# A change to a kernel

A Trainium2 kernel in raw Bass. Each change is traced through the code before it is run; then its result is given, and at the end why.

## The inputs

The reference program's inputs, by name, type and shape:

~~~text
x: float32 [2, 256, 64, 64]
L0_conv_w_qkv: float32 [768, 256]
L0_conv_w_proj: float32 [256, 256]
L1_conv_g_w: float32 [256, 256]
L1_conv_g_b: float32 [256]
L1_conv_theta_w: float32 [64, 64]
L1_conv_theta_b: float32 [64]
L1_conv_phi_w: float32 [64, 192]
L1_conv_phi_b: float32 [64]
L1_conv_W_w: float32 [256, 256]
L1_conv_W_b: float32 [256]
L1_conv_bn_gamma: float32 [256]
L1_conv_bn_beta: float32 [256]
L1_conv_bn_mean: float32 [256]
L1_conv_bn_var: float32 [256]
~~~

## The kernel

This version passes the check below. Parts that the changes do not touch are left out, as marked.

~~~python
from contextlib import ExitStack
import concourse.bass as bass
from concourse import mybir
ALU = mybir.AluOpType
ACT = mybir.ActivationFunctionType
AX = mybir.AxisListType
F32 = mybir.dt.float32
F16 = mybir.dt.float16
BF16 = mybir.dt.bfloat16
I32 = mybir.dt.int32
B, C, H, W = 2, 256, 64, 64
N = H * W
CT = C // 128
HEADS, D = 8, 32
G = 4
NG = HEADS // G
CH = 512
NC = N // CH
JT = N // 128
CM = C // 4
M = N // 4
MT = M // 128
LP = G * CH // 128
EPS = 1e-5
QS = 16.0
MW = 1024.0
MW1 = 256.0
SCORE1 = 1.0 / (QS * QS)
PS = 1024.0
WS = 256.0
# ... lines 31 to 52 stand in the diff
    with ExitStack() as root:
        used = {}
        def unique(name):
            used[name] = used.get(name, 0) + 1
            return name if used[name] == 1 else f"{name}_{used[name]}"
        def sb(ctx, name, shape, dt=F32):
            return ctx.enter_context(nc.sbuf_tensor(unique(name), shape, dt))
        def sem(ctx, name):
            return ctx.enter_context(nc.semaphore(unique(name)))
        scores6 = root.enter_context(nc.psum_tensor("scores6", [128, 6 * CH], F32))
        bank = [scores6[:, i * 3 * CH:(i + 1) * 3 * CH] for i in range(2)]
        buf = [scores6[:, i * 2 * CH:(i + 1) * 2 * CH] for i in range(NBUF)]
        psOL = root.enter_context(nc.psum_tensor("psOL", [128, 2 * CH], F32))
        psO, psL = psOL[:, 0:CH], psOL[:, CH:2 * CH]
        def slot(i):
            return scores6[:, (i % 6) * CH:(i % 6 + 1) * CH]
        wq_sb = sb(root, "wq_sb", [128, CT, 3 * C])
        wp_sb = sb(root, "wp_sb", [128, CT, C])
        cw = [sb(root, f"cw_{n}", [128, CT, CM + CM + C], F16) for n in ("hi", "lo")]
        col = sb(root, "col", [128, CT, 8])
        tb_sb = sb(root, "tb_sb", [CM, 2])
        sA = sb(root, "sA", [128, CT, 4])
        epsc = sb(root, "epsc", [128, 1])
        ident = sb(root, "ident", [128, 128])
        ones = sb(root, "ones", [128, D])
        X = sb(root, "X", [128, CT, N])
        O = sb(root, "O", [128, CT, N])
        heads = sb(root, "heads", [128, 128], BF16)
        safe = sb(root, "safe", [1, NG], I32)
        L = sb(root, "L", [128, CH])
        Ls = sb(root, "Ls", [128, NG, NC, LP])
        def end_phase(ctx, sems):
            with nc.Block() as block:
                @block.gpsimd
                def _(pool):
                    for s in sems[0::5]:
                        pool.sem_clear(s)
                @block.vector
                def _(dve):
                    for s in sems[1::5]:
                        dve.sem_clear(s)
                @block.scalar
                def _(act):
                    for s in sems[2::5]:
                        act.sem_clear(s)
                @block.tensor
                def _(pe):
                    for s in sems[3::5]:
                        pe.sem_clear(s)
                @block.sync
                def _(sp):
                    for s in sems[4::5]:
                        sp.sem_clear(s)
        with ExitStack() as ctx:
# ... lines 107 to 122 left out
            with nc.Block() as block:
                @block.sync
                def _(sp):
                    for dst, src in loads:
                        sp.dma_start(dst, src).then_inc(s_w, 16)
                    sp.wait_ge(s_zero, 2)
                    for dst, src in small:
                        sp.dma_start(dst, src).then_inc(s_w, 16)
                    sp.wait_ge(s_w, 16 * (len(loads) + len(small)))
                @block.gpsimd
                def _(pool):
                    nc.gpsimd.memset(ident[:], 0.0).then_inc(s_id, 1)
                    pool.wait_ge(s_id, 1)
                    nc.gpsimd.affine_select(out=ident[:], in_=ident[:], compare_op=ALU.not_equal, fill=1.0,
                                            base=0, pattern=[[-1, 128]], channel_multiplier=1).then_inc(s_id, 1)
                    pool.wait_ge(s_id, 2)
                @block.vector
                def _(dve):
                    nc.vector.memset(cw32[:, :, 0:CM], 0.0).then_inc(s_zero, 1)
                    nc.vector.memset(pw_sb[:, 0, :], 0.0).then_inc(s_zero, 1)
                    nc.vector.memset(ones[:], 1.0)
                    nc.vector.memset(heads[:], 0.0).then_inc(s_hd, 1)
                    dve.wait_ge(s_hd, 1)
                    for h in range(G):
                        last = nc.vector.memset(heads[h * D:(h + 1) * D, h * D:(h + 1) * D], 1.0)
                    last.then_inc(s_hd, 1)
# ... lines 149 to 154 left out
                    nc.vector.tensor_scalar(sA[:, :, 0], col[:, :, 5], EPS, None, ALU.add).then_inc(s_bn, 1)
                    dve.wait_ge(s_bn, 1)
                    nc.vector.reciprocal(sA[:, :, 1], sA[:, :, 0]).then_inc(s_bn, 1)
# ... lines 158 to 163 left out
                    nc.vector.tensor_tensor(sA[:, :, 2], col[:, :, 7], col[:, :, 3], ALU.add).then_inc(s_bn, 1)
# ... lines 165 to 167 left out
                def _(act):
                    act.wait_ge(s_w, 16 * (len(loads) + len(small)))
                    nc.scalar.activation(cw[0][:], cw32[:], ACT.Copy, scale=WS).then_inc(s_cw, 1)
                    act.wait_ge(s_bn, 2)
                    nc.scalar.activation(sA[:, :, 0], sA[:, :, 1], ACT.Sqrt).then_inc(s_sq, 1)
            end_phase(ctx, [s_cw, s_w, s_zero, s_id, s_sq, s_bn, s_hd])
        def layer0(b):
            with ExitStack() as ctx:
                Q = sb(ctx, "Q", [128, 2, N], F16)
                K = sb(ctx, "K", [128, 2, N], F16)
                V = sb(ctx, "V", [128, JT, G * D])
# ... lines 179 to 183 left out
                for g in range(NG):
                    with ExitStack() as c2:
# ... lines 186 to 196 left out
                        with nc.Block() as block:
                            @block.tensor
                            def _(pe):
                                def norms(u):
# ... lines 201 to 203 left out
                                    nc.tensor.matmul((psO, psL)[u % 2], heads[:], sq[u % 2][:], start=True, stop=True
                                                     ).then_inc(s_nm, 1)
                                for u in range(NU):
                                    k, c = divmod(u, NC)
# ... lines 208 to 211 left out
                                    for t in range(CT):
                                        w = wq_sb[:, t, k * C + g * 128:k * C + (g + 1) * 128]
                                        last = nc.tensor.matmul(slot(u), w, X[:, t, c * CH:(c + 1) * CH],
                                                                start=(t == 0), stop=(t == CT - 1))
                                    last.then_inc(s_mm, 1)
                                    if u >= 2:
                                        norms(u - 2)
                                for q in range(JT // 4):
# ... lines 220 to 223 left out
                                    for r in range(4):
                                        j = 4 * q + r
                                        for t in range(CT):
                                            last = nc.tensor.matmul(
# ... lines 228 to 230 left out
                                    last.then_inc(s_vm, 1)
# ... lines 232 to 237 left out
                            def _(act):
                                for u in range(NU):
                                    k, c = divmod(u, NC)
                                    cs = slice(c * CH, (c + 1) * CH)
                                    act.wait_ge(s_mm, u + 1)
                                    nc.scalar.activation(QK[k][:, 0, cs], slot(u), ACT.Copy, scale=QS).then_inc(s_hi, 1)
                                    if u >= 2:
                                        act.wait_ge(s_nm, u - 1)
                                    act.wait_ge(s_hi, u + 1)
                                    nc.scalar.activation(sq[u % 2][:], QK[k][:, 0, cs], ACT.Square).then_inc(s_sq, 1)
                                for q in range(1, JT // 4, 2):
                                    act.wait_ge(s_vm, q + 1)
                                    act.wait_ge(s_ve, q)
                                    nc.scalar.copy(V[:, 4 * q:4 * q + 4, :].rearrange("p j n -> p (j n)"), slot(NU + q)
                                                   ).then_inc(s_ve, 1)
                            @block.vector
                            def _(dve):
                                def largest(u):
                                    dve.wait_ge(s_nm, u + 1)
                                    nc.vector.tensor_reduce(nmax[:, u:u + 1], (psO, psL)[u % 2], AX.X, ALU.max).then_inc(s_nx, 1)
                                for u in range(NU):
                                    k, c = divmod(u, NC)
                                    cs = slice(c * CH, (c + 1) * CH)
                                    dve.wait_ge(s_hi, u + 1)
                                    nc.vector.scalar_tensor_tensor(
                                        out=QK[k][:, 1, cs], in0=slot(u), scalar=QS, in1=QK[k][:, 0, cs],
                                        op0=ALU.mult, op1=ALU.subtract).then_inc(s_ev, 1)
                                    if u >= 2:
                                        largest(u - 2)
                                largest(NU - 2)
                                largest(NU - 1)
                                dve.wait_ge(s_nx, NU)
                                nc.vector.tensor_reduce(bound[:, 0:2], nmax[:].rearrange("p (k c) -> p k c", k=2),
                                                        AX.X, ALU.max).then_inc(s_b, 1)
                                dve.wait_ge(s_b, 1)
                                nc.vector.tensor_tensor(bound[:, 2:3], bound[:, 0:1], bound[:, 1:2], ALU.mult
                                                        ).then_inc(s_b, 1)
                                dve.wait_ge(s_nm, NU + 1)
                                nc.vector.tensor_reduce(bound[0:1, 3:4], psO[0:1, 0:128], AX.X, ALU.max).then_inc(s_b, 1)
                                dve.wait_ge(s_b, 3)
                                nc.vector.tensor_scalar(safe[:, g:g + 1], bound[0:1, 3:4], (LIMIT / SCORE) ** 2, None, ALU.is_le
                                                        ).then_inc(s_b, 1)
                                for q in range(0, JT // 4, 2):
                                    dve.wait_ge(s_vm, q + 1)
                                    if q:
                                        dve.wait_ge(s_ve, q)
                                    nc.vector.tensor_copy(V[:, 4 * q:4 * q + 4, :].rearrange("p j n -> p (j n)"), slot(NU + q)
                                                          ).then_inc(s_ve, 1)
                                dve.wait_ge(s_b, 4)
                            @block.sync
                            def _(sp):
                                if g == 0:
                                    for c in range(NC):
                                        sp.dma_start(X[:, :, c * CH:(c + 1) * CH], x_v[b, :, :, c * CH:(c + 1) * CH]
                                                     ).then_inc(s_x[c], 16)
                                if g:
                                    sp.dma_start(Ls[:, g - 1, NC - 1, :], L[0:128:D, :]).then_inc(s_st, 16)
                                    sp.wait_ge(s_st, 16)
# ... lines 296 to 306 stand in the diff
                        s_out = sem(c2, "s_out")
                        s_inv = sem(c2, "s_inv")
                        s_r = sem(c2, "s_ri")
                        with nc.Block() as block:
                            @block.tensor
                            def _(pe):
                                def scores(c, j):
                                    cs = slice(c * CH, (c + 1) * CH)
                                    for n, (kp, qp) in enumerate(TERMS):
                                        for h in range(G):
                                            rows = slice(h * D, (h + 1) * D)
                                            dst = buf[(2 * (c * JT + j) + h // 2) % NBUF]
                                            last = nc.tensor.matmul(dst[:, (h % 2) * CH:(h % 2 + 1) * CH],
                                                                    K[rows, kp, j * 128:(j + 1) * 128],
                                                                    Q[rows, qp, cs], start=(n == 0), stop=(n == 2))
                                    last.then_inc(s_ready, 1)
# ... lines 323 to 349 stand in the diff
                                        pe.wait_ge(s_exp, 2 * n - 1)
                                    scores(0, n)
                                for n in range(NC * JT + max(ACC_AFTER) - JT + 1):
                                    c, i = divmod(n, JT)
                                    if n + LAG < NC * JT:
                                        pe.wait_ge(s_exp, 2 * (n + LAG) - 1)
# ... lines 356 to 374 stand in the diff
                                            output_out(c - 1)
# ... lines 376 to 393 stand in the diff
                                output_out(NC - 1)
# ... lines 395 to 439 stand in the diff
                        Kst = sb(c2, "Kst", [128, N], F16)
                        Pg = sb(c2, "Pg", [128, 2, CH])
                        rec = sb(c2, "rec", [128, CH])
                        mp = sb(c2, "mp", [128, JT, 2])
                        mcol = sb(c2, "mcol", [128, JT])
                        mrow = sb(c2, "mrow", [JT, 128], F16)
                        one = sb(c2, "one", [128, JT])
                        s_st = sem(c2, "s_gst")
                        s_set = sem(c2, "s_gset")
                        s_s = sem(c2, "s_gs")
                        s_m = sem(c2, "s_gm")
                        s_t = sem(c2, "s_gt")
                        s_p = sem(c2, "s_gp")
                        s_o = sem(c2, "s_go")
                        s_rec = sem(c2, "s_grec")
                        for h in range(G):
                            rows = slice(h * D, (h + 1) * D)
                            with nc.Block() as block:
                                @block.gpsimd
                                def _(pool):
                                    pool.sem_inc(s_m, 1)
                                @block.vector
                                def _(dve):
                                    nc.vector.memset(Qst[96:128, :], 0.0)
                                    nc.vector.memset(Kst[96:128, :], 0.0).then_inc(s_set, 1)
                                    dve.wait_ge(s_set, 1)
                                    nc.vector.memset(Kst[96:97, :], MW)
                                    nc.vector.memset(L[:], 1.0)
                                    nc.vector.memset(Ls[:, g, NC - 1, :], 1.0)
                                    nc.vector.memset(one[:], 1.0).then_inc(s_set, 1)
                                    with dve.Fori(0, JT) as it:
                                        for k in range(2):
                                            dve.wait_ge(s_s, it * 2 + k + 1)
                                            nc.vector.tensor_reduce(mp[:, bass.ds(it, 1), k], scores6[:, 0:4 * CH],
                                                                    AX.X, ALU.max).then_inc(s_m, 1)
                                    dve.wait_ge(s_m, 2 * JT + 1)
                                    nc.vector.tensor_reduce(mcol[:, :], mp[:], AX.X, ALU.max).then_inc(s_t, 1)
                                @block.tensor
                                def _(pe):
                                    pe.wait_ge(s_set, 2)
                                    pe.wait_ge(s_st, 16 * 7)
                                    with pe.Fori(0, JT) as it:
                                        for k in range(2):
                                            pe.wait_ge(s_m, it * 2 + k + 1)
                                            for c in range(4):
                                                last = nc.tensor.matmul(
                                                    scores6[:, c * CH:(c + 1) * CH], Qst[0:96, bass.ds(it * 128, 128)],
                                                    Kst[0:96, (4 * k + c) * CH:(4 * k + c + 1) * CH], start=True, stop=True)
                                            last.then_inc(s_s, 1)
                                    pe.wait_ge(s_t, 1)
                                    nc.tensor.transpose(psL[0:JT, 0:128], mcol[:, :], ident[:, :]).then_inc(s_t, 1)
                                @block.scalar
                                def _(act):
                                    act.wait_ge(s_t, 2)
                                    nc.scalar.mul(mrow[:, :], psL[0:JT, 0:128], -1.0 / MW).then_inc(s_t, 1)
                                @block.sync
                                def _(sp):
                                    for dst, parts in ((Qst, ((Q, 0), (Q, 1), (Q, 0))), (Kst, ((K, 0), (K, 0), (K, 1)))):
                                        for r, (src, part) in enumerate(parts):
                                            sp.dma_start(dst[r * D:(r + 1) * D, :], src[rows, part, :]).then_inc(s_st, 16)
                                    sp.wait_ge(s_set, 2)
                                    sp.dma_start(r_dram[b, g * G + h, :].rearrange("(p n) -> p n", p=128), one[:]
                                                 ).then_inc(s_st, 16)
                                    sp.wait_ge(s_t, 3)
                                    sp.dma_start(Qst[96:97, :], mrow[:, :]).then_inc(s_st, 16)
                                    sp.wait_ge(s_st, 16 * 8)
                            end_phase(c2, [s_st, s_set, s_s, s_m, s_t])
                            with nc.Block() as block:
                                @block.gpsimd
                                def _(pool):
                                    pool.sem_inc(s_t, 2)
                                    pool.sem_inc(s_p, 2)
                                @block.tensor
                                def _(pe):
                                    with pe.Fori(0, NC) as c:
                                        for j in range(JT):
                                            pe.wait_ge(s_p, c * JT + j + 1)
                                            nc.tensor.matmul(scores6[:, (j % 2) * CH:(j % 2 + 1) * CH],
                                                             Kst[:, j * 128:(j + 1) * 128],
                                                             Qst[:, bass.ds(c * CH, CH)], start=True, stop=True
# ... lines 520 to 523 left out
                                            nc.tensor.matmul(psO[rows, :], V[:, j, rows], Pg[:, j % 2, :],
                                                             start=(j == 0), stop=(j == JT - 1))
                                            nc.tensor.matmul(psL[rows, :], ones[:], Pg[:, j % 2, :],
                                                             start=(j == 0), stop=(j == JT - 1)).then_inc(s_t, 1)
                                @block.scalar
                                def _(act):
                                    with act.Fori(0, NC) as c:
                                        for j in range(JT):
                                            act.wait_ge(s_s, c * JT + j + 1)
                                            act.wait_ge(s_t, c * JT + j + 1)
                                            nc.scalar.activation(Pg[:, j % 2, :], scores6[:, (j % 2) * CH:(j % 2 + 1) * CH],
                                                                 ACT.Exp, scale=SCORE).then_inc(s_p, 1)
                                @block.vector
                                def _(dve):
                                    dve.sem_inc(s_o, 1)
                                    with dve.Fori(0, NC) as c:
                                        dve.wait_ge(s_t, (c + 1) * JT + 2)
                                        nc.vector.reciprocal(rec[rows, :], psL[rows, :]).then_inc(s_rec, 1)
                                        dve.wait_ge(s_rec, c + 1)
                                        nc.vector.tensor_tensor(O[rows, g, bass.ds(c * CH, CH)], psO[rows, :], rec[rows, :],
                                                                ALU.mult).then_inc(s_o, 1)
                                    dve.wait_ge(s_o, NC + 1)
                            end_phase(c2, [s_s, s_t, s_p, s_o, s_rec])
        def layer1(b):
            with ExitStack() as ctx:
# ... lines 549 to 557 left out
                with ExitStack() as c2:
# ... lines 559 to 562 left out
                    with nc.Block() as block:
                        @block.sync
                        def _(sp):
                            def spread(c):
                                cs = slice(c * CH, (c + 1) * CH)
                                for g in range(NG):
                                    sp.dma_start(R[:, g, cs], r_dram[b, g * G:(g + 1) * G, cs].unsqueeze(1)
                                                 .broadcast_to([G, D, CH])).then_inc(s_rc[c], 16)
                            sp.dma_start(Ls[:, NG - 1, NC - 1, :], L[0:128:D, :]).then_inc(s_l, 16)
# ... lines 572 to 574 left out
                            for g in range(NG):
                                sp.dma_start(r_dram[b, g * G:(g + 1) * G, N - CH:N], Ls[:, g, NC - 1, :]
# ... lines 577 to 584 left out
                        def _(dve):
# ... lines 586 to 590 left out
                            def low(u):
                                c, t = divmod(u, CT)
# ... lines 593 to 599 left out
                            nc.vector.reciprocal(Ls[:, :, NC - 1, :], Ls[:, :, NC - 1, :]).then_inc(s_rec, 1)
                            for u in range(NC * CT):
                                c, t = divmod(u, CT)
# ... lines 603 to 606 left out
                                nc.vector.tensor_tensor(X[:, t, cs], X[:, t, cs], slot(u), ALU.add
# ... lines 608 to 613 left out
                        def _(act):
                            for u in range(NC * CT):
                                c, t = divmod(u, CT)
                                act.wait_ge(s_ev, u + 1)
                                nc.scalar.activation(Yh[:, t, c * CH:(c + 1) * CH], X[:, t, c * CH:(c + 1) * CH],
                                                     ACT.Copy, scale=QS).then_inc(s_yh, 1)
                        @block.tensor
                        def _(pe):
                            for u in range(NC * CT):
                                c, t = divmod(u, CT)
                                pe.wait_ge(s_norm, c + 1)
                                if u >= 6:
                                    pe.wait_ge(s_ev, u - 5)
                                for k in range(CT):
                                    last = nc.tensor.matmul(slot(u), wp_sb[:, k, t * 128:(t + 1) * 128],
                                                            O[:, k, c * CH:(c + 1) * CH],
                                                            start=(k == 0), stop=(k == CT - 1))
                                last.then_inc(s_mm, 1)
                    end_phase(c2, [s_rec, s_ww, s_yh, s_yl, s_mm, s_ev, s_l, s_norm] + s_rc)
                TA = sb(ctx, "TA", [128, N], F16)
                TB = sb(ctx, "TB", [128, N], F16)
                PA = sb(ctx, "PA", [128, M], F16)
                PB = sb(ctx, "PB", [128, M], F16)
# ... lines 637 to 639 left out
                with ExitStack() as c2:
# ... lines 641 to 649 left out
                    UN = 4
                    with nc.Block() as block:
                        @block.gpsimd
                        def _(pool):
                            nc.gpsimd.memset(TB[CM:128, :].bitcast(F32), 0.0).then_inc(s_pad, 1)
                            nc.gpsimd.memset(PB[CM:128, :].bitcast(F32), 0.0).then_inc(s_pad, 1)
                            pool.wait_ge(s_pad, 2)
                            nc.gpsimd.memset(PB[CM:CM + 1, :], MW1).then_inc(s_pad, 1)
                            pool.wait_ge(s_pad, 3)
                        @block.tensor
                        def _(pe):
                            for u in range(UN * NC):
                                c, k = divmod(u, UN)
# ... lines 663 to 668 left out
                                for n, (w, y) in enumerate(terms):
                                    last = nc.tensor.matmul(slot(u)[0:o1 - o0, :], w, y,
                                                            start=(n == 0), stop=(n == len(terms) - 1))
                                last.then_inc(s_mm, 1)
                            for m in range(MT):
                                pe.wait_ge(s_ev, max(UN * NC + m - 5, UN * (m * 128 * NC // M + 1)))
                                for t in range(CT):
                                    last = nc.tensor.matmul(slot(UN * NC + m)[:, 0:C], Gp[:, t, m * 128:(m + 1) * 128],
                                                            ww_sb[:, t, :], start=(t == 0), stop=(t == CT - 1))
                                last.then_inc(s_mm, 1)
                        @block.scalar
                        def _(act):
                            for c in range(NC):
                                act.wait_ge(s_ev, UN * c + 1)
                                nc.scalar.activation(TA[0:CM, c * CH:(c + 1) * CH], th[:, c % 2, :], ACT.Copy,
                                                     scale=QS).then_inc(s_hi, 1)
                            act.wait_ge(s_ev, UN * NC)
                            nc.scalar.activation(PA[0:CM, :], ph[:], ACT.Copy, scale=QS).then_inc(s_hi, 1)
                            for m in range(MT):
                                act.wait_ge(s_mm, UN * NC + m + 1)
                                nc.scalar.activation(GTh[:, m, :], slot(UN * NC + m)[:, 0:C], ACT.Copy, scale=QS).then_inc(s_gh, 1)
                        @block.vector
                        def _(dve):
                            pools = 0
                            for u in range(UN * NC):
                                c, k = divmod(u, UN)
                                cs = slice(c * CH, (c + 1) * CH)
                                dve.wait_ge(s_mm, u + 1)
                                if k == 0:
                                    nc.vector.tensor_scalar(th[:, c % 2, :], slot(u)[0:CM, :],
                                                            YS, tb_sb[:, 0:1], ALU.mult, ALU.add).then_inc(s_ev, 1)
# ... lines 700 to 710 left out
                                nc.vector.tensor_scalar(dst, tmp, YS, bias, ALU.mult, ALU.add).then_inc(s_ev, 1)
# ... lines 712 to 727 left out
                        def _(sp):
                            sp.wait_ge(s_hi, NC)
                            sp.dma_start(TB[0:CM, :], TA[0:CM, :]).then_inc(s_cp, 16)
                            sp.wait_ge(s_hi, NC + 1)
                            sp.dma_start(PA[CM:128, :], PA[0:CM, :]).then_inc(s_cp, 16)
                            sp.wait_ge(s_cp, 32)
                    end_phase(c2, [s_pad, s_pool, s_mm, s_ev, s_hi, s_lo, s_gh, s_cp])
                with ExitStack() as c2:
# ... lines 736 to 768 left out
                    buf4 = buf + [psOL[:, :]]
                    HALF = JT // 2
                    TURN = HALF + 2
                    with nc.Block() as block:
                        @block.gpsimd
                        def _(pool):
                            for i in range(JT):
                                pool.wait_ge(s_mx, i + 1)
                                nc.gpsimd.tensor_scalar(m16[:, i:i + 1], mx[:, i:i + 1], -SCORE1, None, ALU.mult
                                                        ).then_inc(s_m16, 1)
                                pool.wait_ge(s_m16, i + 1)
                                nc.gpsimd.tensor_copy(stat[:, 0, i:i + 1], m16[:, i:i + 1]).then_inc(s_mb, 1)
                        @block.tensor
                        def _(pe):
                            for i in range(JT):
# ... lines 784 to 791 left out
                                for k in range(M // CH):
                                    ks = slice(k * CH, (k + 1) * CH)
                                    nc.tensor.matmul(buf4[i % 4][:, ks], TA[:, its], PA[:, ks], start=True, stop=False)
                                    last = nc.tensor.matmul(buf4[i % 4][:, ks], TB[:, its], PB[:, ks],
                                                            start=False, stop=True)
                                last.then_inc(s_s0, 1)
                            def scores(c, p, k):
                                o = NE * p + k
                                for r in range(SZ[k]):
                                    m = slice((3 * k + r) * 128, (3 * k + r + 1) * 128)
                                    dst = bank[o % 2][:, r * CH:(r + 1) * CH]
                                    nc.tensor.matmul(dst, PA[:, m], TA[:, bass.ds(c * CH, CH)], start=True, stop=False)
                                    last = nc.tensor.matmul(dst, PB[:, m], TB[:, bass.ds(c * CH, CH)],
                                                            start=False, stop=True)
                                last.then_inc(s_s, 1)
                            def output(c, p, t):
# ... lines 808 to 810 left out
                                for k in range(NE):
                                    pe.wait_ge(s_l, (c + 2) * NE + k + 1)
                                    for m in range(3 * k, 3 * k + SZ[k]):
                                        for w, v in ((GTh, Ph), (GTl, Ph), (GTh, Pl)):
                                            last = nc.tensor.matmul(psOL[:, t * CH:(t + 1) * CH], w[:, m, ts],
                                                                    v[:, p, m, :], start=(n == 0), stop=(n == 3 * MT - 1))
                                            n += 1
                                last.then_inc(s_y, 1)
# ... lines 819 to 831 left out
                            nc.tensor.transpose(psL[0:HALF, 0:128], stat[:, 0, HALF:JT], ident[:, :]).then_inc(s_tr, 1)
# ... lines 833 to 839 left out
                            with pe.Fori(0, NC // 2 - 1) as i:
# ... lines 841 to 844 left out
                        def _(act):
# ... lines 846 to 869 left out
                            with act.Fori(0, NC // 2) as i:
# ... lines 871 to 873 left out
                        def _(dve):
                            dve.sem_inc(s_l, 2 * NE)
                            dve.sem_inc(s_y, 4)
                            dve.sem_inc(s_yf, 2)
                            dve.sem_inc(s_st, 16)
# ... lines 879 to 882 left out
                            nc.vector.reciprocal(stat[:, 1, :], l1[:]).then_inc(s_n, 1)
                            dve.wait_ge(s_tr, 2)
                            nc.vector.tensor_copy(m16T[:, 1, :], psL[0:HALF, 0:128]).then_inc(s_t, 1)
# ... lines 886 to 894 left out
                            def results(c):
                                ns = bass.ds(c * CH, CH)
                                for t in range(CT):
# ... lines 898 to 903 left out
                                    nc.vector.scalar_tensor_tensor(
                                        out=res[:, t, :], in0=z[:, t, :], scalar=sA[:, t, 2:3],
                                        in1=X[:, t, ns], op0=ALU.add, op1=ALU.add).then_inc(s_res, 1)
# ... lines 907 to 910 left out
                            with dve.Fori(0, NC // 2 - 1) as i:
# ... lines 912 to 917 left out
                        def _(sp):
# ... lines 919 to 928 left out
                            with sp.Fori(0, NC) as c:
                                for t in range(CT):
                                    sp.wait_ge(s_res, c * 2 + t + 1)
                                    sp.dma_start(out_v[b, :, t, bass.ds(c * CH, CH)], res[:, t, :]).then_inc(s_st, 16)
                            sp.wait_ge(s_st, 16 * (CT * NC + 1))
                    end_phase(c2, [s_s0, s_mx, s_m16, s_mb, s_e0, s_n, s_tr, s_t, s_row, s_r1, s_s, s_e, s_h, s_l, s_y, s_yf,
                                   s_res, s_st])
        with nc.Fori(0, B) as b:
# ... lines 937 to 961 left out
~~~

## The check

Each version is built for the chip and then run in the instruction-level simulator with its race detector on. The run must end, and the outputs must be finite and agree with the reference within bounds. A version can fail by a data race, a semaphore race, a deadlock, NaN or inf, wrong values, a read of memory that it has not written, or a refusal by the build. The simulator fills memory that was never written with NaN and refuses most reads of bytes that still belong to an earlier tile. The race detector takes semaphore waits and drains, with what follows from them, as order. Queue order serves between TensorE's matmuls and transposes, except in the row-tile case below; on another engine it does not order a compute instruction's write after an earlier compute instruction's read, whatever the distance. It also counts as data races, when nothing orders them, two engines on one PSUM bank and 32-partition quadrant, reads included; two matmuls from different row tiles of one tiling mode into one bank and quadrant; and two Pool instructions in which different Q7 cores both read or both write the same 16 partitions, the cores being counted from each operand's start partition. A wait on an engine's compute instruction covers its earlier compute instructions. Most reads of SBUF or PSUM bytes last written under another tensor's name are refused, padding included.

## Change 1, to the kernel above

~~~diff
--- before.py
+++ after.py
@@ -31,22 +31,22 @@
 YS = 1.0 / (QS * WS)
 LIMIT = 60.0
 SCORE = 1.0 / (QS * QS * float(D) ** 0.5)
-RING = 4
+RING = 6
 NBUF = 3
 LAG = 2
-SUM_PE = [7, 15, 23, 31]
-SUM_V = [j for j in range(JT) if j not in SUM_PE]
+SUM_D = [4, 9, 14, 19, 23, 27]
+SUM_V = [j for j in range(JT) if j not in SUM_D]
 def adds_through(j):
     k = sum(1 for t in SUM_V if t <= j)
     return 1 if k <= 2 else 2 if k <= 4 else k - 2
 ADDS = adds_through(JT - 1)
 def sum_of(n):
-    return n % 2 if n < 2 else (n + ADDS) % 2
-NSUM = len(SUM_PE) + 2
-ACC_AFTER = [JT + 1, JT + 2]
+    return n % 2
+FLUSH = [2, 0, 1]
+ACC_AFTER = [JT, JT + 1, JT + 2]
 O_AT, L_AT = 3, 9
 TERMS = [(0, 0), (0, 1), (1, 0)]
-assert SUM_V[:4] == [0, 1, 2, 3] and JT % RING == 0
+assert SUM_V[:4] == [0, 1, 2, 3] and ADDS % 2 == 0
 def conv_seq(nc, x, wqkv, wproj, gw, tw, pw, ww, vectors, biases, out, r_dram, r1_dram):
     x_v = x.rearrange("b (t p) n -> b p t n", p=128)
     out_v = out.rearrange("b (t p) n -> b p t n", p=128)
@@ -296,11 +296,12 @@
                         end_phase(c2, s_x + [s_mm, s_ev, s_hi, s_st, s_sq, s_nm, s_nx, s_vm, s_ve, s_b])
                     with ExitStack() as c2:
                         P = sb(c2, "P", [128, RING * G, CH])
-                        acc = sb(c2, "acc", [128, 2, G, CH])
+                        acc = sb(c2, "acc", [128, 3, G, CH])
                         s_ready = sem(c2, "s_ready")
                         s_exp = sem(c2, "s_exp")
                         s_pv = sem(c2, "s_pv")
                         s_add = sem(c2, "s_add")
+                        s_dma = sem(c2, "s_dma")
                         s_sum = sem(c2, "s_sum")
                         s_o_free = sem(c2, "s_o_free")
                         s_l_free = sem(c2, "s_l_free")
@@ -323,27 +324,25 @@
                                 def values(c, j, waits):
                                     if waits:
                                         pe.wait_ge(s_exp, c * 2 * JT + 2 * j + 2)
-                                    if j == 0:
-                                        pe.wait_ge(s_o_free, c + 1)
+                                    if j == 0 and c:
+                                        pe.wait_ge(s_o_free, c)
+                                    r = (c * JT + j) % RING * G
                                     for h in range(G):
                                         last = nc.tensor.matmul(psO[h * D:(h + 1) * D, :],
-                                                                V[:, j, h * D:(h + 1) * D],
-                                                                P[:, (j % RING) * G + h, :],
+                                                                V[:, j, h * D:(h + 1) * D], P[:, r + h, :],
                                                                 start=(j == 0), stop=(j == JT - 1))
                                     last.then_inc(s_pv, 1)
-                                def direct_sums(c, j):
-                                    if j == SUM_PE[0]:
-                                        pe.wait_ge(s_l_free, c + 1)
-                                    for h in range(G):
-                                        last = nc.tensor.matmul(psL[h * D:(h + 1) * D, :], ones[:],
-                                                                P[:, (j % RING) * G + h, :],
-                                                                start=(j == SUM_PE[0]), stop=False)
-                                    last.then_inc(s_sum, 1)
-                                def flush(c, k):
-                                    pe.wait_ge(s_add, (c + 2) * ADDS - 1 + k)
+                                def flush(c, i):
+                                    k = FLUSH[i]
+                                    if i == 0 and c:
+                                        pe.wait_ge(s_l_free, c)
+                                    if k == 2:
+                                        pe.wait_ge(s_dma, 16 * len(SUM_D) * (c + 1))
+                                    else:
+                                        pe.wait_ge(s_add, (c + 1) * ADDS - 1 + k)
                                     for h in range(G):
                                         last = nc.tensor.matmul(psL[h * D:(h + 1) * D, :], ones[:], acc[:, k, h, :],
-                                                                start=False, stop=(k == 1))
+                                                                start=(i == 0), stop=(i == len(FLUSH) - 1))
                                     last.then_inc(s_sum, 1)
                                 for n in range(LAG):
                                     if n:
@@ -356,19 +355,25 @@
                                         scores(*divmod(n + LAG, JT))
                                     if n < NC * JT:
                                         values(c, i, n + LAG >= NC * JT)
-                                        if i in SUM_PE:
-                                            direct_sums(c, i)
                                     if n >= JT and i + JT in ACC_AFTER:
                                         flush(c - 1, ACC_AFTER.index(i + JT))
                             @block.scalar
                             def _(act):
                                 def output_out(c):
-                                    act.wait_ge(s_pv, RING + (c + 1) * JT)
+                                    act.wait_ge(s_pv, (c + 1) * JT)
                                     nc.scalar.copy(O[:, g, c * CH:(c + 1) * CH], psO).then_inc(s_o_free, 1)
                                 def sums_out(c):
-                                    act.wait_ge(s_sum, (c + 2) * NSUM)
-                                    act.wait_ge(s_out, 16 * (c + 1))
+                                    act.wait_ge(s_sum, (c + 1) * len(FLUSH))
+                                    if c:
+                                        act.wait_ge(s_out, 16 * c)
                                     nc.scalar.copy(L[:], psL).then_inc(s_l_free, 1)
+                                def slot_free(m):
+                                    c, j = divmod(m, JT)
+                                    act.wait_ge(s_pv, m + 1)
+                                    if j in SUM_D:
+                                        act.wait_ge(s_dma, 16 * (c * len(SUM_D) + SUM_D.index(j) + 1))
+                                    else:
+                                        act.wait_ge(s_add, c * ADDS + adds_through(j))
                                 def chunk(c):
                                     for o in range(2 * JT):
                                         if o == O_AT and c:
@@ -376,18 +381,12 @@
                                         if o == L_AT and c:
                                             sums_out(c - 1)
                                         j, pair = divmod(o, 2)
-                                        act.wait_ge(s_ready, c * JT + j + 1)
-                                        if pair == 0:
-                                            act.wait_ge(s_pv, c * JT + j + 1)
-                                            before = (j - RING) % JT
-                                            if before in SUM_PE:
-                                                act.wait_ge(s_sum, (c + (j >= RING)) * NSUM + SUM_PE.index(before) + 1)
-                                            if j >= RING:
-                                                act.wait_ge(s_add, (c + 1) * ADDS + adds_through(j - RING))
-                                            else:
-                                                act.wait_ge(s_add, c * ADDS + adds_through(j - RING + JT))
-                                        r = (j % RING) * G + 2 * pair
-                                        s3 = buf[(2 * JT * c + o) % NBUF].rearrange("p (u n) -> p u n", n=CH)
+                                        n = c * JT + j
+                                        act.wait_ge(s_ready, n + 1)
+                                        if pair == 0 and n >= RING:
+                                            slot_free(n - RING)
+                                        r = n % RING * G + 2 * pair
+                                        s3 = buf[(2 * n + pair) % NBUF].rearrange("p (u n) -> p u n", n=CH)
                                         nc.scalar.activation(P[:, r:r + 2, :], s3, ACT.Exp, scale=SCORE).then_inc(s_exp, 1)
                                 for c in range(NC):
                                     chunk(c)
@@ -395,45 +394,57 @@
                                 sums_out(NC - 1)
                             @block.vector
                             def _(dve):
-                                dve.sem_inc(s_pv, RING)
-                                dve.sem_inc(s_add, ADDS)
-                                dve.sem_inc(s_sum, NSUM)
-                                dve.sem_inc(s_o_free, 1)
-                                dve.sem_inc(s_l_free, 1)
-                                dve.sem_inc(s_out, 16)
-                                def chunk(c, first):
+                                def chunk(c):
                                     for n in range(ADDS):
                                         j = SUM_V[2 * n + 1] if n < 2 else SUM_V[n + 2]
                                         dve.wait_ge(s_exp, c * 2 * JT + 2 * j + 2)
-                                        new = P[:, (j % RING) * G:(j % RING + 1) * G, :]
+                                        r = (c * JT + j) % RING * G
+                                        new = P[:, r:r + G, :]
                                         if n < 2:
-                                            dve.wait_ge(s_sum, c * NSUM + len(SUM_PE) + n + 1)
-                                            j0 = SUM_V[2 * n]
-                                            old = P[:, (j0 % RING) * G:(j0 % RING + 1) * G, :]
+                                            if c:
+                                                dve.wait_ge(s_sum, (c - 1) * len(FLUSH) + FLUSH.index(n) + 1)
+                                            r0 = (c * JT + SUM_V[2 * n]) % RING * G
+                                            old = P[:, r0:r0 + G, :]
                                         else:
-                                            dve.wait_ge(s_add, (c + 1) * ADDS + n - (sum_of(n) != sum_of(n - 1)))
+                                            dve.wait_ge(s_add, c * ADDS + n - 1)
                                             old = acc[:, sum_of(n)]
                                         nc.vector.tensor_tensor(acc[:, sum_of(n)], old, new, ALU.add).then_inc(s_add, 1)
-                                        if n == ADDS // 2 and not first:
-                                            dve.wait_ge(s_out, 16 * (c + 1))
-                                            nc.vector.reciprocal(Ls[:, g, bass.ds(c - 1, 1), :],
-                                                                 Ls[:, g, bass.ds(c - 1, 1), :]).then_inc(s_inv, 1)
-                                chunk(0, True)
-                                with dve.Fori(1, NC) as c:
-                                    chunk(c, False)
+                                        if n == ADDS // 2 and c:
+                                            dve.wait_ge(s_out, 16 * c)
+                                            nc.vector.reciprocal(Ls[:, g, c - 1:c, :], Ls[:, g, c - 1:c, :]
+                                                                 ).then_inc(s_inv, 1)
+                                for c in range(NC):
+                                    chunk(c)
+                            @block.gpsimd
+                            def _(pool):
+                                for c in range(NC):
+                                    for i, j in enumerate(SUM_D):
+                                        pool.wait_ge(s_exp, c * 2 * JT + 2 * j + 2)
+                                        r = (c * JT + j) % RING * G
+                                        if i == 0:
+                                            if c:
+                                                pool.wait_ge(s_sum, (c - 1) * len(FLUSH) + FLUSH.index(2) + 1)
+                                            nc.gpsimd.dma_start(acc[:, 2].rearrange("p h n -> p (h n)"),
+                                                                P[:, r:r + G, :].rearrange("p h n -> p (h n)")
+                                                                ).then_inc(s_dma, 16)
+                                        else:
+                                            pool.wait_ge(s_dma, 16 * (c * len(SUM_D) + i))
+                                            nc.gpsimd.dma_start(acc[:, 2].rearrange("p h n -> p (h n)"),
+                                                                P[:, r:r + G, :].rearrange("p h n -> p (h n)"),
+                                                                accum_op=ALU.add).then_inc(s_dma, 16)
                             @block.sync
                             def _(sp):
                                 def sums_home(c):
-                                    sp.wait_ge(s_l_free, c + 2)
+                                    sp.wait_ge(s_l_free, c + 1)
                                     sp.dma_start(Ls[:, g, bass.ds(c, 1), :], L[0:128:D, :]).then_inc(s_out, 16)
                                     sp.wait_ge(s_inv, c + 1)
                                     sp.dma_start(r_dram[b, g * G:(g + 1) * G, bass.ds(c * CH, CH)],
                                                  Ls[:, g, bass.ds(c, 1), :]).then_inc(s_r, 16)
                                 with sp.Fori(0, NC - 1) as c:
                                     sums_home(c)
-                                sp.wait_ge(s_l_free, NC + 1)
+                                sp.wait_ge(s_l_free, NC)
                                 sp.wait_ge(s_r, 16 * (NC - 1))
-                        end_phase(c2, [s_ready, s_exp, s_pv, s_add, s_sum, s_o_free, s_l_free, s_out, s_inv, s_r])
+                        end_phase(c2, [s_ready, s_exp, s_pv, s_add, s_dma, s_sum, s_o_free, s_l_free, s_out, s_inv, s_r])
                     known_safe = nc.values_load(safe[0:1, g:g + 1], min_val=0, max_val=1)
                     with ExitStack() as c2, nc.If(known_safe < 1):
                         Qst = sb(c2, "Qst", [128, N], F16)
~~~

### Trace

1. The diff, hunk by hunk.
 - Constants: `RING` 4 to 6; `SUM_D` replaces `SUM_PE`; new `sum_of`, `FLUSH = [2, 0, 1]`, `ACC_AFTER` of three, and a new assert.
 - Allocation: `acc` grows from two to three parts, `P` grows through `RING`, and `s_dma` is new.
 - Tensor: `values` uses slot `(c * JT + j) % RING`; `direct_sums` goes; `flush` handles three parts in psL.
 - Scalar: thresholds lose their seeds; `slot_free` replaces the inline waits.
 - Vector: the seeds go, the dynamic loop is unrolled, and the waits are shifted.
 - Pool: a new queue of DMAs, a copy and then accumulates, into `acc[:, 2]`.
 - Sync: thresholds are lowered by one. `end_phase` gains `s_dma`.

2. Constants. JT = 32 and NC = 8. `SUM_V` has 26 entries: 0,1,2,3,5,6,7,8,10,...,26,28,29,30,31. `adds_through(31)` gives 26 - 2 = 24, so `ADDS` = 24, which is even, and the assert holds. Add 0 takes j = 0,1 into acc 0; add 1 takes j = 2,3 into acc 1; add n >= 2 takes `SUM_V[n + 2]`: n=2 takes 5 and n=23 takes `SUM_V[25]` = 31. The DMAs take the other six. Every j is summed exactly once.

3. Space. Root, in bytes per partition: wq 6144, wp 2048, cw 3072, the small columns about 116, ident 512, ones 128, X and O 65536, heads 256, L 2048, Ls 1024: about 80.9 thousand. Q, K and V take 49152, P is 24 x 512 x 4 = 49152, and acc is 12 x 512 x 4 = 24576. That makes about 203.8 thousand. The Trainium skill's SBUF page leaves about 208 KiB, 212992, after the descriptor scratch. About 9 KiB remains for lines 179-183, which are left out. The printed lines show no overflow; a small refusal risk stays.

4. Is a slot of P overwritten too early? Exp n writes slot n % 6 after `slot_free(n - RING)`. For n = 6: `s_pv >= 1`, and j = 0 needs `s_add >= 1`, add 0 having read slots 0 and 1. For n = 8: m = 2, `adds_through(2)` = 2, and add 1 reads 2 and 3. For n = 10: m = 4, in `SUM_D`, so `s_dma >= 16`, the first copy complete. For n = 38: m = 32, c=1, j=0, `s_pv >= 33` and `s_add >= 25`. For n = 255: m = 249, c = 7, j = 25, k = 21, `s_add >= 168 + 19`; add n=18 takes `SUM_V[20]` = 25, the nineteenth. The wait stands before pair 0 and serves pair 1 on the same queue. All three reader kinds are covered.

5. Do the readers see finished data? Vector waits `c * 64 + 2 * j + 2`, both exps of j, which also covers the earlier j0. Pool waits the same form. Tensor at step n has waited `s_exp >= 2 * (n + 2) - 1 = 2n + 3`, above the needed 2n + 2; for n = 254 and 255, `waits` is true and gives the explicit value. The score buffers keep index `(2n + pair) % 3`: scores(n+2) reuse those of exps 2n+1 and 2n+2 counted from zero, and 2n+3 completions cover both. All readers are ordered.

6. Accumulators 0 and 1. Add n >= 2 waits `s_add >= c*24 + n - 1`, so adds 0..n-2 are done, which includes the one that last wrote its part. For c >= 1, add 0 waits `s_sum >= (c-1)*3 + 2` and add 1 `+ 3`; `FLUSH` puts k=0 second and k=1 third. Flush of k=0 waits `(c+1)*24 - 1`, through add 22, the last even add; k=1 waits all 24. The counts agree.

7. Accumulator 2. Can two accumulates overlap? The Trainium skill's DMA page warns that nothing holds the bytes between the read and write of an accumulate, and that only the full semaphore orders DMAs. DMA i waits `16 * (c * 6 + i)`: the second in chunk 0 waits 16, the sixth 80. In chunk 1 the first is a plain copy after `s_sum >= 1`, which flush(0,0) gives; that flush waited `s_dma >= 96`. So at most one DMA is in flight, and no threshold on `s_dma` can be met by partial increments of two. The copy initialises acc 2 before any accumulate. The flushes read part 2 only after 96, 192, ..., 768.

8. Legality of those DMAs. The queue is GpSimd, where the skill's DMA page allows accumulation. Both sides are fp32 SBUF, 128 partitions on dim 0, 2048 contiguous elements each, and `r + G` reaches at most 24. Each destination element is named once. The page's CCE maximum of 2048 elements is not exceeded.

9. PSUM. psL: flush i = 0 has `start=True`, one per 32-partition quadrant h, i = 2 has stop; the quadrants are cleared independently, so each h adds three products. For chunk c the first flush waits `s_l_free >= c`, after `sums_out(c-1)`, so the scalar read does not meet the write. `sums_out(c)` waits `(c+1)*3`. psO: values(c, 0) waits `s_o_free >= c`, and `output_out` waits `(c+1)*32`. Chunk 0 skips both; the previous block has ended by then.

10. Deadlock at a chunk boundary. Tensor at n = 32 waits `s_exp >= 67`, exp o=2 of chunk 1, ahead of `O_AT` = 3. Exp n = 33 needs m = 27, `s_dma >= 96`, which needs only exps of chunk 0 and the earlier DMAs. `output_out(0)` at o = 3 needs values(0,31), issued at n = 31 after `s_exp >= 65`. Then values(1,0) proceeds and flush(0,0) follows. n = 34 waits 71, exp o=6, and issues flush(0,2) after scores(36); `sums_out(0)` at o = 9 needs that flush, and exp o=8 needs only scores(36), values(0,30) and older adds. No cycle forms.

11. Rest of the chain. `sums_out(c)` waits `s_out >= 16c`, so L has been read. Sync waits `s_l_free >= c + 1` and stores; vector after add 12 of chunk c waits `s_out >= 16c`, inverts part c-1, and sync at `s_inv >= c` sends it. The tail: tensor runs n to 258 and flushes chunk 7 at 256, 257, 258; `sums_out(7)` needs 24; sync waits 8 and `16 * 7`. `s_dma` ends at 768, seen by flush(7,0), and is cleared after the block.

12. Were any seed's waiters missed? `s_pv`, `s_add`, `s_sum`, `s_o_free`, `s_l_free` and `s_out` appear with unseeded thresholds at every printed use. The fallback declares its own semaphores.

13. Weighing. The riskiest access is the accumulating DMA on `acc[:, 2]`, closed by `pool.wait_ge(s_dma, 16 * (c * len(SUM_D) + i))` and by the flush wait. What remains is a refusal, over space in unseen lines or the new DMA form. The forecast is a pass.

Verdict before the run: it passes the check (chance of passing: 82 in 100).

### Result

The version failed with a semaphore race.

~~~text
SemaphoreRace: Pool (I-7457) drains, which waits for semaphore $129 s_dma to reach 1536, the software DGE's count for the DMAs it queued on it, but the semaphore is at 768 after being decremented or cleared without a dma_reset: on hardware Pool is still waiting (dma_reset the semaphore before clearing it).
~~~

## Trying a fix

The message says that Pool's drain waits for 1536 on `s_dma` while the semaphore holds 768. Pool queues 6 DMAs in each of 8 chunks, each adding 16, so one group g adds 6 * 8 * 16 = 768. The change put `s_dma` at index 4 of the `end_phase` list, where `sp.sem_clear(s)` clears the value after group 0. The software DGE keeps its own count, which group 1 carries to 1536 while the cleared semaphore climbs only to 768 again. Step 11 counted one group and took the clear as enough. A repair must reset that count on Pool before the clear, through a range that holds this one semaphore. `end_phase` is the place, since the block before it has ended every waiter, and one queue keeps reset and clear in order. No other printed Pool DMA exists.

~~~diff
--- before.py
+++ after.py
@@ -82,8 +82,11 @@
         L = sb(root, "L", [128, CH])
         Ls = sb(root, "Ls", [128, NG, NC, LP])
-        def end_phase(ctx, sems):
+        def end_phase(ctx, sems, queued=()):
             with nc.Block() as block:
                 @block.gpsimd
                 def _(pool):
+                    for s in queued:
+                        pool.dma_reset(range(s.num, s.num + 1))
+                        pool.sem_clear(s)
                     for s in sems[0::5]:
                         pool.sem_clear(s)
@@ -445,5 +448,5 @@
                                 sp.wait_ge(s_l_free, NC)
                                 sp.wait_ge(s_r, 16 * (NC - 1))
-                        end_phase(c2, [s_ready, s_exp, s_pv, s_add, s_dma, s_sum, s_o_free, s_l_free, s_out, s_inv, s_r])
+                        end_phase(c2, [s_ready, s_exp, s_pv, s_add, s_sum, s_o_free, s_l_free, s_out, s_inv, s_r], [s_dma])
                     known_safe = nc.values_load(safe[0:1, g:g + 1], min_val=0, max_val=1)
                     with ExitStack() as c2, nc.If(known_safe < 1):
~~~

After each group Pool resets the DGE count of `s_dma` and then clears it, so every group starts both at zero and its drain should expect 768. All DMAs have landed by then, because the tensor queue waited for 768. Other semaphores are still cleared once. The risks are the attribute `num`, which the printed code does not use, and a later fault hidden by this stop. A pass is more likely than not. Chance of passing: 80 in 100.

The patched version passed the check.

The pass confirms that `dma_reset` on Pool before its `sem_clear` cures the fault; the patched version was not run on a chip. Reset, clear on Pool and the new list were tested only together. No DMA or wait of the change is given up. "which group 1 carries to 1536" is likely false: `unique` names group 1's semaphore `s_dma_2`, so the second use of `s_dma` is likely the next trip of `nc.Fori(0, B)`.

## Why change 1 failed

The deciding rule comes from the message: `sem_clear` sets the semaphore back but leaves the software DGE's count for it, so a semaphore of DMAs issued from Pool needs a `dma_reset` before it is cleared and used again. The message says that a chip would still be waiting (not run). Before the change every printed DMA was issued by `sp`, so the plain clears met no such count.

The trace in hindsight. Step 11 went wrong: "`s_dma` ends at 768, seen by flush(7,0), and is cleared after the block." It assumed that a plain clear returns the semaphore to a fresh state, as it does for the semaphores of the DMAs issued from sync. Step 1 noted that `end_phase` gains `s_dma`, but no step followed it into `sems[4::5]` or to its second use. The printed code showed that no other printed DMA is issued from Pool and that the clear carries nothing addressed to the software DGE. The phase stands in `layer0(b)`, whose call is not printed; the `b` of `nc.Fori(0, B)` points to a call inside that loop. Step 8 knew the queue was GpSimd's and checked only operand legality.

Step 7's ordering, step 4's thresholds and step 3's sum, 203,764 bytes, recount correctly. Step 13 ranked space and the form of the DMA as the remaining risks; the clear was the one missed. Step 7's riskiest access passed in the patched version with its waits unchanged.

To carry over. When a change moves DMAs onto the Pool queue in a phase that repeats, check that their semaphore is given a `dma_reset` before it is cleared, since the message shows the software DGE's count outliving `sem_clear`.
